# Prologue reshuffle: weight splits spread differently over the engines, folded-bias products moved in time, and the stack-filling DMAs put into a helper

A Trainium2 kernel in raw Bass, reviewed for correctness before it was run.

## The reference

~~~python
import numpy as np
import jax
import jax.numpy as jnp
def _softmax(x, axis=-1):
    return jax.nn.softmax(x, axis=axis)
def _gelu(x):
    return jax.nn.gelu(x, approximate=True)
def _silu(x):
    return jax.nn.silu(x)
def _sigmoid(x):
    return jax.nn.sigmoid(x)
def _layernorm(x, axis=-1, eps=1e-05):
    m = jnp.mean(x, axis=axis, keepdims=True)
    v = jnp.var(x, axis=axis, keepdims=True)
    return (x - m) / jnp.sqrt(v + eps)
def _scatter_add(tgt, idx, src, axis=0):
    return tgt.at[idx].add(src)
def _segment_sum(src, seg, n):
    return jax.ops.segment_sum(src, seg, n)
kernel_name = 'mk_adj_seq_d1_adj_r2_32b762'
def setup_inputs(seed: int=0):
    np.random.seed(seed)
    _w = jnp.asarray
    def _rec_inputs():
        import jax
        import jax.numpy as jnp
        _gk = jax.random.key(seed)
        x = -0.0005207 + 1.001 * jax.random.normal(jax.random.fold_in(_gk, 1), (32, 256, 256), jnp.float32)
        _w = (1.0 + jnp.arange(256, dtype=jnp.float32)) ** (-0.5)
        _w = _w / _w.mean()
        _pij = jnp.clip(0.0625 * _w[:, None] * _w[None, :], 0.0, 1.0)
        _a = jax.random.uniform(jax.random.fold_in(_gk, 2), (32, 256, 256)) < _pij
        adj = _a
        return (x, adj)
    x, adj = _rec_inputs()
    def _L0_gnn_setup():
        import jax, jax.numpy as jnp
        import numpy as np
        HIDDEN = 256
        HEADS = 8
        HEAD_DIM = HIDDEN // HEADS
        D_FF = 4 * HIDDEN
        NEG = -1000000000.0
        def _layernorm(x, g, b, eps=1e-05):
            mu = jnp.mean(x, axis=-1, keepdims=True)
            var = jnp.var(x, axis=-1, keepdims=True)
            return (x - mu) * jax.lax.rsqrt(var + eps) * g + b
        key = jax.random.key(seed)
        ks = jax.random.split(key, 16)
        B, S = (2, 1024)
        s = 1.0 / np.sqrt(HIDDEN)
        inp = {'x': jax.random.normal(ks[0], (B, S, HIDDEN), dtype=jnp.float32), 'adj_mask': jax.random.bernoulli(ks[1], 0.5, (B, S, S)), 'ln1_g': jnp.ones((HIDDEN,), jnp.float32), 'ln1_b': jnp.zeros((HIDDEN,), jnp.float32), 'ln2_g': jnp.ones((HIDDEN,), jnp.float32), 'ln2_b': jnp.zeros((HIDDEN,), jnp.float32), 'Wq': jax.random.uniform(ks[2], (HIDDEN, HIDDEN), jnp.float32, -s, s), 'bq': jnp.zeros((HIDDEN,), jnp.float32), 'Wk': jax.random.uniform(ks[3], (HIDDEN, HIDDEN), jnp.float32, -s, s), 'bk': jnp.zeros((HIDDEN,), jnp.float32), 'Wv': jax.random.uniform(ks[4], (HIDDEN, HIDDEN), jnp.float32, -s, s), 'bv': jnp.zeros((HIDDEN,), jnp.float32), 'Wo': jax.random.uniform(ks[5], (HIDDEN, HIDDEN), jnp.float32, -s, s), 'bo': jnp.zeros((HIDDEN,), jnp.float32), 'W1': jax.random.uniform(ks[6], (HIDDEN, D_FF), jnp.float32, -s, s), 'b1': jnp.zeros((D_FF,), jnp.float32), 'W2': jax.random.uniform(ks[7], (D_FF, HIDDEN), jnp.float32, -1.0 / np.sqrt(D_FF), 1.0 / np.sqrt(D_FF)), 'b2': jnp.zeros((HIDDEN,), jnp.float32)}
        return inp
    _L0_gnn_all = _L0_gnn_setup()
    _L0_gnn_in = {k: v for k, v in _L0_gnn_all.items() if k in ('ln1_g', 'ln1_b', 'ln2_g', 'ln2_b', 'Wq', 'bq', 'Wk', 'bk', 'Wv', 'bv', 'Wo', 'bo', 'W1', 'b1', 'W2', 'b2')}
    del _L0_gnn_all
    return {'x': x, 'adj': adj, 'L0_gnn_ln1_g': _L0_gnn_in['ln1_g'], 'L0_gnn_ln1_b': _L0_gnn_in['ln1_b'], 'L0_gnn_ln2_g': _L0_gnn_in['ln2_g'], 'L0_gnn_ln2_b': _L0_gnn_in['ln2_b'], 'L0_gnn_Wq': _L0_gnn_in['Wq'], 'L0_gnn_bq': _L0_gnn_in['bq'], 'L0_gnn_Wk': _L0_gnn_in['Wk'], 'L0_gnn_bk': _L0_gnn_in['bk'], 'L0_gnn_Wv': _L0_gnn_in['Wv'], 'L0_gnn_bv': _L0_gnn_in['bv'], 'L0_gnn_Wo': _L0_gnn_in['Wo'], 'L0_gnn_bo': _L0_gnn_in['bo'], 'L0_gnn_W1': _L0_gnn_in['W1'], 'L0_gnn_b1': _L0_gnn_in['b1'], 'L0_gnn_W2': _L0_gnn_in['W2'], 'L0_gnn_b2': _L0_gnn_in['b2']}
def reference(x, adj, L0_gnn_ln1_g, L0_gnn_ln1_b, L0_gnn_ln2_g, L0_gnn_ln2_b, L0_gnn_Wq, L0_gnn_bq, L0_gnn_Wk, L0_gnn_bk, L0_gnn_Wv, L0_gnn_bv, L0_gnn_Wo, L0_gnn_bo, L0_gnn_W1, L0_gnn_b1, L0_gnn_W2, L0_gnn_b2):
    import jax
    import jax.numpy as jnp
    def _L0_gnn_ref(x, adj_mask, ln1_g, ln1_b, ln2_g, ln2_b, Wq, bq, Wk, bk, Wv, bv, Wo, bo, W1, b1, W2, b2):
        import jax, jax.numpy as jnp
        import numpy as np
        HIDDEN = 256
        HEADS = 8
        HEAD_DIM = HIDDEN // HEADS
        D_FF = 4 * HIDDEN
        NEG = -1000000000.0
        def _layernorm(x, g, b, eps=1e-05):
            mu = jnp.mean(x, axis=-1, keepdims=True)
            var = jnp.var(x, axis=-1, keepdims=True)
            return (x - mu) * jax.lax.rsqrt(var + eps) * g + b
        B, S, H = x.shape
        nx = _layernorm(x, ln1_g, ln1_b)
        q = (nx @ Wq + bq).reshape(B, S, HEADS, HEAD_DIM)
        k = (nx @ Wk + bk).reshape(B, S, HEADS, HEAD_DIM)
        v = (nx @ Wv + bv).reshape(B, S, HEADS, HEAD_DIM)
        scores = jnp.einsum('bqhd,bkhd->bhqk', q, k) / np.sqrt(HEAD_DIM)
        scores = jnp.where(adj_mask[:, None, :, :], scores, NEG)
        attn = jax.nn.softmax(scores, axis=-1)
        out = jnp.einsum('bhqk,bkhd->bqhd', attn, v).reshape(B, S, H)
        out = out @ Wo + bo
        x = x + out
        nx = _layernorm(x, ln2_g, ln2_b)
        mlp = jax.nn.gelu(nx @ W1 + b1, approximate=False) @ W2 + b2
        return x + mlp
    x = _L0_gnn_ref(x, adj, L0_gnn_ln1_g, L0_gnn_ln1_b, L0_gnn_ln2_g, L0_gnn_ln2_b, L0_gnn_Wq, L0_gnn_bq, L0_gnn_Wk, L0_gnn_bk, L0_gnn_Wv, L0_gnn_bv, L0_gnn_Wo, L0_gnn_bo, L0_gnn_W1, L0_gnn_b1, L0_gnn_W2, L0_gnn_b2)
    return x
_drawn_inputs = setup_inputs
def setup_inputs(seed=0):
    import zlib
    import numpy as np
    out = dict(_drawn_inputs(seed))
    spreads = {'L0_gnn_ln1_g': (1.0, 0.6),
     'L0_gnn_ln1_b': (0.0, 0.1),
     'L0_gnn_ln2_g': (1.0, 0.2),
     'L0_gnn_ln2_b': (0.0, 0.381),
     'L0_gnn_bq': (0.0, 0.8),
     'L0_gnn_bk': (0.0, 0.8),
     'L0_gnn_bv': (0.0, 0.1),
     'L0_gnn_bo': (0.0, 0.1),
     'L0_gnn_b1': (0.0, 0.1),
     'L0_gnn_b2': (0.0, 0.1)}
    factors = {}
    for name, (base, spread) in spreads.items():
        noise = np.random.default_rng([zlib.crc32(name.encode()), seed]).standard_normal(out[name].shape)
        drawn = base * np.exp(spread * noise) if base else spread * noise
        out[name] = jnp.asarray(drawn.astype(out[name].dtype))
    for name, factor in factors.items():
        out[name] = (out[name] * factor).astype(out[name].dtype)
    return out
~~~

## The kernel before

This version passed the check below.

Parts that the change does not touch are left out, as marked.

~~~python
from contextlib import ExitStack
import concourse.bass as bass
from concourse import mybir
ALU = mybir.AluOpType
ACT = mybir.ActivationFunctionType
AX = mybir.AxisListType
F32 = mybir.dt.float32
F32R = mybir.dt.float32r
U8 = mybir.dt.uint8
P = 128
HEADS = 8
LN_EPS = 1e-5
MASKED = 1e30
HUGE = 3e38
DENSE_BANK = {
    "W2_0": 1, "W2_1": 2, "RT0": 0, "LN1T0": 1, "RT1": 0, "LN1T1": 1, "RT2": 0, "QK0": 1, "QK1": 2, "RT3": 0,
    "Wo0": 1, "QK2": 0, "Wo1": 2, "V0": 1, "V1": 2, "LN2T0": 1, "LN2T1": 2, "QK3": 0,
    "W1_0": 1, "W1_1": 2, "W1_2": 0, "W1_3": 1, "W1_4": 2, "W1_5": 0, "W1_6": 2, "W1_7": 0,
}
DENSE_BANKS = 3
COPIED_BY_ACT = (0, 2, 5, 7, 9, 11, 13, 15)
STEPS = 16
MLP_UNITS = (4, 4, 2, 2, 2, 2, 2, 1, 2, 2, 2, 1, 2, 1, 2, 1)
class Plan:
# ... lines 25 to 29 left out
    def units(self, j):
# ... lines 31 to 36 left out
        return [n for n in DENSE_BANK if there(n)]
    def bank(self, name):
        return DENSE_BANK[name]
    def uses(self, j, name, back=0):
# ... lines 41 to 51 left out
        return j * each + (before(first) + here - each * (first + back))
def wait(engine, semaphore, count):
    if isinstance(count, int) and count <= 0:
        return
    engine.wait_ge(semaphore, count)
def copied(step, by_act):
    return sum((s in COPIED_BY_ACT) == by_act for s in range(step + 1))
def gnn_block(nc, x, adj, columns, bo_row, b2_row, wq, wk, wv, wo, w1, w2, out):
    B, S, H = x.shape
    FF = w1.shape[1]
    HD = H // HEADS
    KC = H // P
    FC = FF // P
    GB = 2
    G = B // GB
    QT = S // P
    TOK = GB * S
    TILES = TOK // P
    QUADS = GB * KC
    assert (KC, FC, QT, HD, STEPS) == (2, 8, 2, 32, GB * HEADS)
    plan = Plan(G)
    SCALE = float(HD) ** -0.5
    STACK_DMAS = 2 * 4
# ... lines 75 to 77 left out
    with ExitStack() as ctx:
        def sb(name, shape, dt=F32):
            return ctx.enter_context(nc.sbuf_tensor(name, shape, dt))
        def psum(name):
            return ctx.enter_context(nc.psum_tensor(name, [P, 512], F32))
        def sem(name):
            return ctx.enter_context(nc.semaphore(name))
# ... lines 85 to 169 left out
        read = [sem(f"read{i}") for i in range(DENSE_BANKS)]
        def run(engine, body):
            lo, hi = plan.looped
            for j in range(lo):
                body(j)
            with engine.Fori(lo, hi) as j:
                body(j)
            for j in range(hi, G + 2):
                body(j)
        def carried(engine):
            engine.sem_inc(passed, 1)
        def wait_filled(engine, j, unit, back=0):
            wait(engine, filled[plan.bank(unit)], plan.uses(j, unit, back))
        def wait_free(engine, j, unit):
            wait(engine, read[plan.bank(unit)], plan.uses(j, unit) - 1)
        def wait_read(engine, j, unit, back=0):
            wait(engine, read[plan.bank(unit)], plan.uses(j, unit, back))
        def bank_of(unit):
            return dense[plan.bank(unit)]
        def chunks_of(unit):
            return bank_of(unit)[:].rearrange("p (k s) -> p k s", k=KC)
        def hid_lo_count(group, f):
            ready = (hid_lo_by_pool, hid_lo_by_dve)[f % 2]
            return ready, FC // 2 * group + f // 2 + 1
        block = ctx.enter_context(nc.Block())
        @block.sync
        def _(sp):
            sp.dma_start(norm1[:], x_dram[:, 0:TILES]).then_inc(x_ln1_in, 16)
            sp.dma_start(cols[:], columns).then_inc(consts_in, 16)
            sp.dma_start(bo_all[:], bo_row.partition_broadcast(P)).then_inc(consts_in, 16)
            sp.dma_start(b2_all[:], b2_row.partition_broadcast(P)).then_inc(consts_in, 16)
            for name, w in (("wq", wq), ("wk", wk), ("wv", wv), ("wo", wo), ("w1", w1), ("w2", w2)):
                sp.dma_start(raw[name], w.rearrange("(c p) n -> p c n", p=P)).then_inc(w_in[name], 16)
            def body(j):
                if plan.has(j, 1):
                    wait(sp, norm2_ready, TILES * (j - 1))
                    carried(sp)
                    wait(sp, result_seeded, j - 1)
                    carried(sp)
                    sp.dma_start(x_mid[:], x_dram[:, bass.ds((j - 1) * TILES, TILES)]).then_inc(x_mid_in, 16)
                if plan.has(j, 0):
                    wait(sp, mask_ready, j)
                    carried(sp)
                    sp.dma_start(adj_u8[:], adj_dram[:, bass.ds(j * TILES, TILES)]).then_inc(adj_in, 16)
                if plan.has(j, 2):
                    for u in range(GB):
                        wait_read(sp, j, f"W2_{u}")
                        carried(sp)
                        sp.dma_start(out_dram[:, bass.ds((j - 2) * TILES + QT * u, QT)],
                                     result[:, QT * u:QT * u + QT]).then_inc(stored, 16)
                if plan.has(j, -1):
                    wait_filled(sp, j, "LN1T1")
                    carried(sp)
                    sp.dma_start(norm1[:], x_dram[:, bass.ds((j + 1) * TILES, TILES)]).then_inc(x_ln1_in, 16)
                if plan.has(j, 0):
                    wait(sp, scores_ready, STEPS * j)
                    carried(sp)
                    for c in range(KC):
                        wait_read(sp, j, f"QK{2 * c}")
                        carried(sp)
                        wait_read(sp, j, f"QK{2 * c + 1}")
                        carried(sp)
                        for g in range(4):
                            for r, parts in enumerate((slice(0, 3, 2), slice(0, 4, 3), slice(1, 3, 1), slice(1, 4, 2))):
                                sp.dma_start(stack[HD * r:HD * r + HD, :, 4 * c + g].bitcast(F32),
                                             proj[HD * g:HD * g + HD, c, parts].bitcast(F32)
                                             ).then_inc(stacked[2 * c + g // 2], 16)
            run(sp, body)
            sp.wait_ge(stored, 16 * GB * G)
        @block.tensor
        def _(pe):
            def beta_products(bank, names, beta):
                column = 0
                for name in names:
                    pe.wait_ge(w_in[name], 16)
                    for m in range(split[name][0].shape[2] // P):
                        for k in range(KC):
                            last = pe.matmul(bank[:, column:column + 1], raw[name][:, k, P * m:P * m + P],
                                             cols[:, beta + k:beta + k + 1], start=(k == 0), stop=(k == KC - 1))
                        column += 1
                last.then_inc(bias_mm, 1)
            pe.wait_ge(consts_in, 16 * 3)
            beta_products(pv_bank, ("wq", "wk", "wv"), BE1)
            pe.wait_ge(ident_ready, 2)
            def three(bank, lhs, rhs, chunks, release=None):
                for c in chunks:
                    for n, (a, b) in enumerate(((0, 0), (0, 1), (1, 0))):
                        last = pe.matmul(bank, lhs(a, c), rhs(b, c), start=(c == 0 and n == 0),
                                         stop=(c == KC - 1 and n == 2))
                if release is not None and KC - 1 in chunks:
                    last.then_inc(release, 1)
            ln1 = (norm1_hi, norm1_lo)
            ln2 = (norm2_hi, norm2_lo)
            att = (attn_hi, attn_lo)
            hid = (hid_hi, hid_lo)
            def scores(a, t):
                b, h = t // HEADS, t % HEADS
                if t in (0, 2, 4, 6):
                    wait(pe, stacked[t // 2], 16 * STACK_DMAS * (a + 1))
                wait(pe, max_ready, 2 * (STEPS * a + t - 1))
                for q in range(QT):
                    last = pe.matmul(score_bank[t % 2][:, S * q:S * q + S],
                                     stack[:, 0, h, S * b + P * q:S * b + P * q + P],
                                     stack[:, 1, h, S * b:S * b + S], start=True, stop=True)
                last.then_inc(scores_ready, 1)
# ... lines 275 to 304 left out
            def turn_inverse(j, quad):
# ... lines 306 to 308 left out
                for q in range(QT):
                    last = pe.transpose(bank_of(unit)[:, P * q:P * q + P],
                                        inv_wide[:, q].rearrange("p g d -> p (g d)"), ident[:])
                last.then_inc(filled[plan.bank(unit)], 1)
            def mlp_out(j, n):
                half, piece, u = n // (2 * FC), n // 2 % FC, n % 2
# ... lines 315 to 325 left out
                if piece == FC - 1 and u == QT - 1:
                    last.then_inc(filled[plan.bank(unit)], 1)
            def turn_norm1(j, k):
                unit = f"LN1T{k}"
                wait_free(pe, j, unit)
                wait(pe, norm1_ready, TILES * (j + 1))
                for t in range(TILES):
                    last = pe.transpose(bank_of(unit)[:, P * t:P * t + P], norm1[:, t, P * k:P * k + P], ident[:])
                last.then_inc(filled[plan.bank(unit)], 1)
            def turn_norm2(j, b):
                unit = f"LN2T{b}"
                wait_free(pe, j, unit)
                for t in range(QT * b, QT * b + QT):
                    wait(pe, norm2_ready, TILES * (j - 1) + t + 1)
                    for k in range(KC):
                        last = pe.transpose(bank_of(unit)[:, S * k + P * (t % QT):S * k + P * (t % QT) + P],
                                            norm2[:, t, P * k:P * k + P], ident[:])
                last.then_inc(filled[plan.bank(unit)], 1)
            def project(j, m, chunks=range(KC)):
                unit, w, c = f"QK{m}", split["wk" if m % 2 else "wq"], m // 2
# ... lines 346 to 369 left out
            def mlp_in(j, f):
# ... lines 371 to 374 left out
                for n, (a, b, k) in enumerate([(a, 0, k) for k in range(KC) for a in (0, 1)] +
# ... lines 376 to 379 left out
                    last = pe.matmul(bank_of(unit)[:], w[a][:, k, P * f:P * f + P], ln2[b][:, k, :],
                                     start=(n == 0), stop=(n == 3 * KC - 1))
                last.then_inc(filled[plan.bank(unit)], 1)
            def body(j):
                now, before, two_before = plan.has(j, 0), plan.has(j, 1), plan.has(j, 2)
                if isinstance(j, int) and j == 0:
                    pe.wait_ge(weights_split, 3)
                if isinstance(j, int) and j == 1:
                    pe.wait_ge(biases_ready, 3)
                    pe.wait_ge(weights_split, 6)
                n = 0
                for t in range(STEPS):
                    if before and 2 <= t < STEPS - 2:
                        scores(j - 1, t + 2)
                    for i in range(MLP_UNITS[t]):
                        if i == MLP_UNITS[t] // 2 and before and t >= 2:
                            turn(j, t - 2)
                        if two_before:
                            mlp_out(j, n)
                        n += 1
                    if now and t in (10, 13):
                        turn_norm1(j, (t - 10) // 3)
                    if before and t % 4 == 3 and t > 3:
                        turn_inverse(j, (t - 7) // 4)
                        values(j, (t - 7) // 4)
                if before:
                    turn(j, 14)
                if now:
                    project(j, 0)
                if before:
                    turn(j, 15)
                if now:
                    project(j, 1)
                if before:
                    turn_inverse(j, 3)
                    values(j, 3)
# ... lines 416 to 427 left out
                if now:
                    project(j, 3, (1,))
                if isinstance(j, int) and j == 0:
                    beta_products(pt_bank[0], ("w1",), BE2)
                    pe.wait_ge(w_in["wo"], 16)
                    pe.wait_ge(bv_spread, 1)
                    for k in range(KC):
                        last = pe.matmul(pt_bank[1][:, 0:H], inv_t[:, 0, P * k:P * k + P], raw["wo"][:, k, :],
                                         start=(k == 0), stop=(k == KC - 1))
                    last.then_inc(bias_mm, 1)
                if now:
                    scores(j, 0)
                    scores(j, 1)
                for f in range(FC):
                    if now and f >= FC - 2:
                        scores(j, f - (FC - 2) + 2)
                    if before:
                        mlp_in(j, f)
            run(pe, body)
        @block.scalar
        def _(act):
            def exps(j, t):
                a = j - 1
                for q in range(QT):
                    wait(act, max_ready, 2 * (STEPS * a + t) + q + 1)
                    nc.scalar.activation(probs[:, t % 4, q, :], probs[:, t % 4, q, :], ACT.Exp,
                                         bias=neg_max[:, t, q:q + 1], scale=-1.0,
                                         accum_out=row_sum[:, t, q:q + 1]).then_inc(probs_ready, 1)
            def copy_turned(j, t):
                if t not in COPIED_BY_ACT:
                    return
                a = j - 1
                wait(act, pt_filled, STEPS * a + t + 1)
                wait(act, pv_done, QUADS * a + t // 4 - 1)
                nc.scalar.copy(probs_t[:, t % 8, :], pt_bank[t % 2][:]).then_inc(pt_by_act, 1)
            def copy_inverse(j, quad):
                unit = f"RT{quad}"
                wait_filled(act, j, unit)
                wait(act, attn_ready, QUADS * (j - 1) + quad - 1)
                nc.scalar.copy(inv_t[:, quad % 2, :], bank_of(unit)[:, 0:S]).then_inc(read[plan.bank(unit)], 1)
            def split_attn(j, quad):
                b, c = quad // KC, quad % KC
                if quad == 0 and plan.has(j, 2):
                    wait_filled(act, j, "W1_7", back=1)
                wait(act, attn_ready, QUADS * (j - 1) + quad + 1)
                nc.scalar.copy(attn_hi[:, c, S * b:S * b + S], attn[:, quad % 2, :]).then_inc(attn_hi_ready, 1)
            def split_norm1(j, k):
                wait_filled(act, j, f"LN1T{k}")
                if k == 0 and plan.has(j, 1):
                    wait_filled(act, j, "QK3", back=1)
                nc.scalar.copy(norm1_hi[:, k, :], bank_of(f"LN1T{k}")[:]).then_inc(norm1_hi_ready, 1)
            def split_norm2(j, b):
                wait_filled(act, j, f"LN2T{b}")
                if b == 0:
                    wait_filled(act, j, "Wo1")
                nc.scalar.copy(norm2_hi[:, :, S * b:S * b + S], chunks_of(f"LN2T{b}")).then_inc(norm2_hi_ready, 1)
            def split_proj(j, m):
                unit = f"QK{m}"
                wait_filled(act, j, unit)
                if m % 2 == 0:
                    wait(act, stacked[m], 16 * STACK_DMAS * j)
                    wait(act, stacked[m + 1], 16 * STACK_DMAS * j)
                nc.scalar.activation(proj[:, m // 2, 2 * (m % 2), :], bank_of(unit)[:], ACT.Identity,
                                     bias=qk_bias[:, 2 * (m % 2) + m // 2:2 * (m % 2) + m // 2 + 1],
                                     scale=1.0).then_inc(proj_hi_ready, 1)
            def copy_v(j, b):
                unit = f"V{b}"
                wait_filled(act, j, unit)
                wait(act, pv_done, QUADS * j)
                nc.scalar.copy(v_nat[:, b].rearrange("p t h -> p (t h)"),
                               bank_of(unit)[:]).then_inc(read[plan.bank(unit)], 1)
            def gelu(j, f):
                unit = f"W1_{f}"
                wait_filled(act, j, unit)
                lo_ready, count = hid_lo_count(j - 1, f)
                wait(act, lo_ready, count - 1)
                nc.scalar.activation(hidden[:, f % 2, :], bank_of(unit)[:], ACT.Gelu, bias=b1_col[:, f:f + 1],
                                     scale=1.0).then_inc(read[plan.bank(unit)], 1)
            def body(j):
                now, before = plan.has(j, 0), plan.has(j, 1)
                if isinstance(j, int) and j == 0:
                    act.wait_ge(biases_ready, 1)
                for t in range(STEPS):
                    if before:
                        if t == 0 and isinstance(j, int) and j == 1:
                            act.wait_ge(biases_ready, 3)
                        exps(j, t)
                        if t >= 2:
# ... lines 516 to 527 left out
                    split_proj(j, 0)
                    split_proj(j, 1)
                if before:
                    copy_inverse(j, 3)
                    split_attn(j, 3)
                if now:
                    split_proj(j, 2)
                    copy_v(j, 0)
                    copy_v(j, 1)
                if before:
                    split_norm2(j, 0)
                    split_norm2(j, 1)
                if now:
                    split_proj(j, 3)
                if isinstance(j, int) and j == 0:
                    for name in ("wo", "w2"):
                        act.wait_ge(w_in[name], 16)
                        nc.scalar.copy(split[name][0][:], raw[name]).then_inc(hi_by_act, 1)
                if before:
                    for f in range(FC):
                        gelu(j, f)
            run(act, body)
        @block.vector
        def _(dve):
            def split_weight(number, name, gain=None):
                hi, lo = split[name]
                dve.wait_ge(w_in[name], 16)
                if gain is None:
                    dve.wait_ge(hi_by_act, {"wo": 1, "w2": 2}[name])
                    nc.vector.tensor_tensor(lo[:], raw[name], hi[:].bitcast(F32), ALU.subtract).then_inc(weights_split, 1)
                    return
                for k in range(KC):
                    nc.vector.tensor_scalar(hi[:, k, :], raw[name][:, k, :], cols[:, gain + k:gain + k + 1], None,
                                            ALU.mult).then_inc(hi_by_dve, 1)
                for k in range(KC):
                    dve.wait_ge(hi_by_dve, KC * number + k + 1)
                    last = nc.vector.scalar_tensor_tensor(
                        out=lo[:, k, :], in0=raw[name][:, k, :], scalar=cols[:, gain + k:gain + k + 1],
                        in1=hi[:, k, :].bitcast(F32), op0=ALU.mult, op1=ALU.subtract)
                last.then_inc(weights_split, 1)
            def row_moments(stats, step, moments, ready, first, tiles, group):
                for t in range(first, first + tiles):
                    wait(dve, step, TILES * group + t + 1)
                    carried(dve)
                    last = nc.vector.bn_aggr(moments[:, t, :], stats[:, t, :])
                last.then_inc(ready, 1)
            def ln1_statistics(group, t):
                if t == 0:
                    wait(dve, x_ln1_in, 16 * (group + 1))
                nc.vector.bn_stats(stats1[:, t, :], norm1[:, t, :]).then_inc(stats1_step, 1)
                if t == TILES - 1:
                    row_moments(stats1, stats1_step, moments1, moments1_ready, 0, TILES, group)
            def ln2_normalise(j, b):
                for t in range(QT * b, QT * b + QT):
                    wait(dve, rstd2_ready, GB * (j - 1) + t // QT + 1)
                    nc.vector.tensor_scalar(norm2[:, t, :], x_mid[:, t, :], moments2[:, t, 0:1], rstd2[:, t:t + 1],
                                            ALU.subtract, ALU.mult).then_inc(norm2_ready, 1)
            def maxima(a, t):
                b = t // HEADS
# ... lines 587 to 594 left out
            def copy_turned(j, t):
# ... lines 596 to 599 left out
                wait(dve, pv_done, QUADS * a + t // 4 - 1)
                nc.vector.tensor_copy(probs_t[:, t % 8, :], pt_bank[t % 2][:]).then_inc(pt_by_dve, 1)
            def invert(j, quad):
                a = j - 1
                wait(dve, wide_ready, QUADS * a + quad)
                wait(dve, probs_ready, 2 * (STEPS * a + 4 * quad + 4))
                nc.vector.reciprocal(row_inv[:], row_sum[:, 4 * quad:4 * quad + 4, :]).then_inc(inv_ready, 1)
                if quad > 0:
                    wait_filled(dve, j, f"RT{quad - 1}")
                wait(dve, inv_ready, QUADS * a + quad + 1)
                nc.vector.tensor_copy(inv_wide[:], row_inv[:].rearrange("p g q -> p q g").unsqueeze(3)
                                      .broadcast_to([P, QT, 4, HD])).then_inc(wide_ready, 1)
            def normalise(j, quad):
                wait(dve, pv_done, QUADS * (j - 1) + quad + 1)
# ... lines 614 to 617 left out
                nc.vector.tensor_tensor(attn[:, quad % 2, :], pv_bank[:, S * (quad % 2):S * (quad % 2) + S],
                                        inv_t[:, quad % 2, :], ALU.mult).then_inc(attn_ready, 1)
            def split_attn(j, quad):
                b, c = quad // KC, quad % KC
                wait(dve, attn_ready, QUADS * (j - 1) + quad + 1)
                wait(dve, attn_hi_ready, QUADS * (j - 1) + quad + 1)
                nc.vector.tensor_tensor(attn_lo[:, c, S * b:S * b + S], attn[:, quad % 2, :],
                                        attn_hi[:, c, S * b:S * b + S].bitcast(F32),
                                        ALU.subtract).then_inc(attn_lo_by_dve, 1)
            def split_norm1(j, k):
                unit = f"LN1T{k}"
                wait(dve, norm1_hi_ready, KC * j + k + 1)
                nc.vector.tensor_tensor(norm1_lo[:, k, :], bank_of(unit)[:], norm1_hi[:, k, :].bitcast(F32),
                                        ALU.subtract).then_inc(read[plan.bank(unit)], 1)
            def split_norm2(j, b):
                unit = f"LN2T{b}"
                wait(dve, norm2_hi_ready, GB * (j - 1) + b + 1)
                nc.vector.tensor_tensor(norm2_lo[:, :, S * b:S * b + S], chunks_of(unit),
                                        norm2_hi[:, :, S * b:S * b + S].bitcast(F32),
                                        ALU.subtract).then_inc(read[plan.bank(unit)], 1)
            def split_proj(j, m):
                unit = f"QK{m}"
                wait(dve, proj_hi_ready, 4 * j + m + 1)
                nc.vector.scalar_tensor_tensor(
                    out=proj[:, m // 2, 2 * (m % 2) + 1, :], in0=bank_of(unit)[:],
                    scalar=qk_bias[:, 2 * (m % 2) + m // 2:2 * (m % 2) + m // 2 + 1],
                    in1=proj[:, m // 2, 2 * (m % 2), :].bitcast(F32), op0=ALU.add, op1=ALU.subtract).then_inc(read[plan.bank(unit)], 1)
            def add_attention(j, b):
                unit = f"Wo{b}"
                wait(dve, x_biased, j)
                wait_filled(dve, j, unit)
                tiles = x_mid[:, QT * b:QT * b + QT, :].rearrange("p t h -> p (t h)")
                nc.vector.tensor_tensor(tiles, bank_of(unit)[:], tiles, ALU.add).then_inc(read[plan.bank(unit)], 1)
                wait_read(dve, j, unit)
                for t in range(QT * b, QT * b + QT):
                    nc.vector.bn_stats(stats2[:, t, :], x_mid[:, t, :]).then_inc(stats2_step, 1)
                row_moments(stats2, stats2_step, moments2, moments2_ready, QT * b, QT, j - 1)
            def add_mlp(j, half):
# ... lines 656 to 658 left out
                tiles = result[:, QT * half:QT * half + QT, :].rearrange("p t h -> p (t h)")
                nc.vector.tensor_tensor(tiles, bank_of(unit)[:], tiles, ALU.add).then_inc(read[plan.bank(unit)], 1)
            def round_hidden(j, f):
                wait_read(dve, j, f"W1_{f}")
                nc.vector.tensor_copy(hid_hi[:, f, :], hidden[:, f % 2, :]).then_inc(hid_hi_ready, 1)
                if f % 2 == 1:
                    wait(dve, hid_hi_ready, FC * (j - 1) + f + 1)
                    nc.vector.tensor_tensor(hid_lo[:, f, :], hidden[:, f % 2, :], hid_hi[:, f, :].bitcast(F32),
                                            ALU.subtract).then_inc(hid_lo_by_dve, 1)
            def body(j):
                now, before, two_before = (plan.has(j, back) for back in (0, 1, 2))
# ... lines 670 to 682 left out
                        add_mlp(j, 0)
                if before:
                    invert(j, 3)
                    copy_turned(j, 14)
                if two_before:
                    add_mlp(j, 1)
                if before:
                    normalise(j, 2)
                if now:
                    split_proj(j, 0)
                if before:
                    split_attn(j, 2)
                    copy_turned(j, 15)
                if now:
                    split_proj(j, 1)
                if before:
                    normalise(j, 3)
                    split_attn(j, 3)
                    add_attention(j, 0)
                if now:
                    split_proj(j, 2)
                if before:
                    add_attention(j, 1)
                    ln2_normalise(j, 0)
                    ln2_normalise(j, 1)
                    split_norm2(j, 0)
                    split_norm2(j, 1)
                if now:
                    split_proj(j, 3)
                if isinstance(j, int) and j == 0:
                    dve.wait_ge(bias_mm, 2)
                    nc.vector.tensor_tensor(b1_col[:], pt_bank[0][:, 0:FC], cols[:, B1:B1 + FC],
                                            ALU.add).then_inc(biases_ready, 1)
                    dve.wait_ge(bias_mm, 3)
                    nc.vector.tensor_tensor(bo_all[:], pt_bank[1][:, 0:H], bo_all[:], ALU.add).then_inc(biases_ready, 1)
                    split_weight(3, "w1", G2)
                    split_weight(None, "wo")
                    split_weight(None, "w2")
                if now:
                    maxima(j, 0)
                    maxima(j, 1)
                for f in range(FC):
                    if before:
                        round_hidden(j, f)
                    if plan.has(j, -1) and 1 <= f <= TILES:
                        ln1_statistics(j + 1, f - 1)
                    if now and f >= FC - 2:
                        maxima(j, f - (FC - 2) + 2)
            for t in range(TILES):
                ln1_statistics(0, t)
            dve.wait_ge(consts_in, 16 * 3)
            split_weight(0, "wq", G1)
            split_weight(1, "wk", G1)
            dve.wait_ge(rstd1_ready, 1)
            for t in range(TILES):
                nc.vector.tensor_scalar(norm1[:, t, :], norm1[:, t, :], moments1[:, t, 0:1], rstd1[:, t:t + 1],
                                        ALU.subtract, ALU.mult).then_inc(norm1_ready, 1)
            split_weight(2, "wv", G1)
            dve.wait_ge(bias_mm, 1)
            nc.vector.tensor_tensor(bv_col[:], pv_bank[:, 4:4 + KC], cols[:, BV:BV + KC], ALU.add).then_inc(bv_ready, 1)
            nc.vector.tensor_tensor(qk_bias[:], pv_bank[:, 0:4], cols[:, BQ:BQ + 4], ALU.add).then_inc(biases_ready, 1)
            dve.wait_ge(bv_ready, 1)
            nc.vector.tensor_copy(inv_t[:, 0, :].rearrange("p (k m) -> p k m", k=KC),
                                  bv_col[:].unsqueeze(2).broadcast_to([P, KC, P])).then_inc(bv_spread, 1)
            run(dve, body)
        @block.gpsimd
        def _(pool):
            nc.gpsimd.memset(neg_half[:], -0.5).then_inc(half_ready, 1)
            nc.gpsimd.memset(ident[:], 0.0).then_inc(ident_ready, 1)
            pool.wait_ge(ident_ready, 1)
            nc.gpsimd.affine_select(out=ident[:], in_=ident[:], compare_op=ALU.not_equal, fill=1.0, base=0,
                                    pattern=[[-1, P]], channel_multiplier=1).then_inc(ident_ready, 1)
            pool.wait_ge(half_ready, 1)
            def inverse_deviation(moments, var, var_ready, rstd, ready, first, count, number):
                tiles = slice(first, first + count)
                carried(pool)
                nc.gpsimd.tensor_scalar(var[:, tiles], moments[:, tiles, 1], LN_EPS, 1.0, ALU.add,
                                        ALU.mult).then_inc(var_ready, 1)
                wait(pool, var_ready, number)
                nc.gpsimd.tensor_tensor(rstd[:, tiles], var[:, tiles], neg_half[:, tiles], ALU.pow).then_inc(ready, 1)
            def split_attn(j, c):
                wait(pool, attn_hi_ready, QUADS * (j - 1) + c + 1)
                nc.gpsimd.tensor_tensor(attn_lo[:, c, 0:S], attn[:, c, :], attn_hi[:, c, 0:S].bitcast(F32),
                                        ALU.subtract).then_inc(attn_lo_by_pool, 1)
            def body(j):
                now, before, two_before = (plan.has(j, back) for back in (0, 1, 2))
                if two_before:
                    wait(pool, stored, 16 * GB * (j - 2))
                    nc.gpsimd.tensor_tensor(result[:], x_mid[:], b2_all[:].unsqueeze(1).broadcast_to([P, TILES, H]),
                                            ALU.add).then_inc(result_seeded, 1)
                if now:
                    wait(pool, moments1_ready, j + 1)
                    inverse_deviation(moments1, var1, var1_ready, rstd1, rstd1_ready, 0, TILES, j + 1)
                    wait(pool, rstd1_ready, j + 1)
                    carried(pool)
                    for t in range(TILES) if not (isinstance(j, int) and j == 0) else ():
                        nc.gpsimd.tensor_scalar(norm1[:, t, :], norm1[:, t, :], moments1[:, t, 0:1],
                                                rstd1[:, t:t + 1], ALU.subtract, ALU.mult).then_inc(norm1_ready, 1)
                if before:
                    if isinstance(j, int) and j == 1:
                        pool.wait_ge(biases_ready, 3)
                    wait(pool, x_mid_in, 16 * j)
                    nc.gpsimd.tensor_tensor(x_mid[:], x_mid[:], bo_all[:].unsqueeze(1).broadcast_to([P, TILES, H]),
                                            ALU.add).then_inc(x_biased, 1)
                    for c in range(KC):
                        split_attn(j, c)
                if now:
                    wait(pool, adj_in, 16 * (j + 1))
                    wait(pool, max_ready, 2 * STEPS * j)
                    carried(pool)
                    nc.gpsimd.tensor_scalar(mask_add[:], adj_u8[:], -1.0, MASKED, ALU.add,
                                            ALU.mult).then_inc(mask_ready, 1)
                if before:
                    for b in range(GB):
                        wait(pool, moments2_ready, GB * (j - 1) + b + 1)
                        inverse_deviation(moments2, var2, var2_ready, rstd2, rstd2_ready, QT * b, QT,
                                          GB * (j - 1) + b + 1)
                    for f in range(0, FC, 2):
                        wait(pool, hid_hi_ready, FC * (j - 1) + f + 1)
                        nc.gpsimd.tensor_tensor(hid_lo[:, f, :], hidden[:, f % 2, :], hid_hi[:, f, :].bitcast(F32),
                                                ALU.subtract).then_inc(hid_lo_by_pool, 1)
            run(pool, body)
def columns_of(*vectors):
    import numpy as np
    return np.ascontiguousarray(np.concatenate([v.reshape(-1, P).T for v in vectors], axis=1))
def kernel(x, adj, L0_gnn_ln1_g, L0_gnn_ln1_b, L0_gnn_ln2_g, L0_gnn_ln2_b, L0_gnn_Wq, L0_gnn_bq, L0_gnn_Wk,
           L0_gnn_bk, L0_gnn_Wv, L0_gnn_bv, L0_gnn_Wo, L0_gnn_bo, L0_gnn_W1, L0_gnn_b1, L0_gnn_W2, L0_gnn_b2):
    import numpy as np
# ... lines 811 to 821 left out
    for name, a in inputs.items():
        a = np.ascontiguousarray(a)
        arrays[f"in_{name}"] = a
        args.append(nc.dram_tensor(f"in_{name}", a.shape, mybir.dt.from_np(a.dtype), kind="ExternalInput").ap())
    args.append(nc.dram_tensor("out", np.asarray(x).shape, F32, kind="ExternalOutput").ap())
# ... lines 827 to 829 left out
~~~

## The change

The change shortens the start of the kernel by taking work off the critical path of group 0. The query and key beta products stay in the prologue, while the value product moves into a gap in the tensor engine's first body. The normalisation of the first tiles runs ahead of the key and value weight splits. The output weight is rounded on the scalar engine at the start, the low halves of `wo` and `w2` move to gpsimd, and the `w1` split goes between two projection splits. The stack DMAs become a helper.

~~~diff
--- before.py
+++ after.py
@@ -190,8 +190,14 @@
             return bank_of(unit)[:].rearrange("p (k s) -> p k s", k=KC)
         def hid_lo_count(group, f):
             ready = (hid_lo_by_pool, hid_lo_by_dve)[f % 2]
             return ready, FC // 2 * group + f // 2 + 1
+        def fill_stack(engine, c):
+            for g in range(4):
+                for r, parts in enumerate((slice(0, 3, 2), slice(0, 4, 3), slice(1, 3, 1), slice(1, 4, 2))):
+                    engine.dma_start(stack[HD * r:HD * r + HD, :, 4 * c + g].bitcast(F32),
+                                     proj[HD * g:HD * g + HD, c, parts].bitcast(F32)
+                                     ).then_inc(stacked[2 * c + g // 2], 16)
         block = ctx.enter_context(nc.Block())
         @block.sync
         def _(sp):
             sp.dma_start(norm1[:], x_dram[:, 0:TILES]).then_inc(x_ln1_in, 16)
@@ -228,19 +234,14 @@
                         wait_read(sp, j, f"QK{2 * c}")
                         carried(sp)
                         wait_read(sp, j, f"QK{2 * c + 1}")
                         carried(sp)
-                        for g in range(4):
-                            for r, parts in enumerate((slice(0, 3, 2), slice(0, 4, 3), slice(1, 3, 1), slice(1, 4, 2))):
-                                sp.dma_start(stack[HD * r:HD * r + HD, :, 4 * c + g].bitcast(F32),
-                                             proj[HD * g:HD * g + HD, c, parts].bitcast(F32)
-                                             ).then_inc(stacked[2 * c + g // 2], 16)
+                        fill_stack(sp, c)
             run(sp, body)
             sp.wait_ge(stored, 16 * GB * G)
         @block.tensor
         def _(pe):
-            def beta_products(bank, names, beta):
-                column = 0
+            def beta_products(bank, names, beta, column=0):
                 for name in names:
                     pe.wait_ge(w_in[name], 16)
                     for m in range(split[name][0].shape[2] // P):
                         for k in range(KC):
@@ -248,9 +249,9 @@
                                              cols[:, beta + k:beta + k + 1], start=(k == 0), stop=(k == KC - 1))
                         column += 1
                 last.then_inc(bias_mm, 1)
             pe.wait_ge(consts_in, 16 * 3)
-            beta_products(pv_bank, ("wq", "wk", "wv"), BE1)
+            beta_products(pv_bank, ("wq", "wk"), BE1)
             pe.wait_ge(ident_ready, 2)
             def three(bank, lhs, rhs, chunks, release=None):
                 for c in chunks:
                     for n, (a, b) in enumerate(((0, 0), (0, 1), (1, 0))):
@@ -396,8 +397,10 @@
                             turn(j, t - 2)
                         if two_before:
                             mlp_out(j, n)
                         n += 1
+                    if t == 12 and isinstance(j, int) and j == 0:
+                        beta_products(pv_bank, ("wv",), BE1, column=4)
                     if now and t in (10, 13):
                         turn_norm1(j, (t - 10) // 3)
                     if before and t % 4 == 3 and t > 3:
                         turn_inverse(j, (t - 7) // 4)
@@ -445,8 +448,10 @@
                         mlp_in(j, f)
             run(pe, body)
         @block.scalar
         def _(act):
+            act.wait_ge(w_in["wo"], 16)
+            nc.scalar.copy(split["wo"][0][:], raw["wo"]).then_inc(hi_by_act, 1)
             def exps(j, t):
                 a = j - 1
                 for q in range(QT):
                     wait(act, max_ready, 2 * (STEPS * a + t) + q + 1)
@@ -539,24 +544,19 @@
                     split_norm2(j, 1)
                 if now:
                     split_proj(j, 3)
                 if isinstance(j, int) and j == 0:
-                    for name in ("wo", "w2"):
-                        act.wait_ge(w_in[name], 16)
-                        nc.scalar.copy(split[name][0][:], raw[name]).then_inc(hi_by_act, 1)
+                    act.wait_ge(w_in["w2"], 16)
+                    nc.scalar.copy(split["w2"][0][:], raw["w2"]).then_inc(hi_by_act, 1)
                 if before:
                     for f in range(FC):
                         gelu(j, f)
             run(act, body)
         @block.vector
         def _(dve):
-            def split_weight(number, name, gain=None):
+            def split_weight(number, name, gain):
                 hi, lo = split[name]
                 dve.wait_ge(w_in[name], 16)
-                if gain is None:
-                    dve.wait_ge(hi_by_act, {"wo": 1, "w2": 2}[name])
-                    nc.vector.tensor_tensor(lo[:], raw[name], hi[:].bitcast(F32), ALU.subtract).then_inc(weights_split, 1)
-                    return
                 for k in range(KC):
                     nc.vector.tensor_scalar(hi[:, k, :], raw[name][:, k, :], cols[:, gain + k:gain + k + 1], None,
                                             ALU.mult).then_inc(hi_by_dve, 1)
                 for k in range(KC):
@@ -694,8 +694,10 @@
                     split_attn(j, 2)
                     copy_turned(j, 15)
                 if now:
                     split_proj(j, 1)
+                if isinstance(j, int) and j == 0:
+                    split_weight(3, "w1", G2)
                 if before:
                     normalise(j, 3)
                     split_attn(j, 3)
                     add_attention(j, 0)
@@ -710,15 +712,19 @@
                 if now:
                     split_proj(j, 3)
                 if isinstance(j, int) and j == 0:
                     dve.wait_ge(bias_mm, 2)
+                    nc.vector.tensor_tensor(bv_col[:], pv_bank[:, 4:4 + KC], cols[:, BV:BV + KC],
+                                            ALU.add).then_inc(bv_ready, 1)
+                    dve.wait_ge(bv_ready, 1)
+                    nc.vector.tensor_copy(inv_t[:, 0, :].rearrange("p (k m) -> p k m", k=KC),
+                                          bv_col[:].unsqueeze(2).broadcast_to([P, KC, P])).then_inc(bv_spread, 1)
+                    dve.wait_ge(bias_mm, 3)
                     nc.vector.tensor_tensor(b1_col[:], pt_bank[0][:, 0:FC], cols[:, B1:B1 + FC],
                                             ALU.add).then_inc(biases_ready, 1)
-                    dve.wait_ge(bias_mm, 3)
+                    dve.wait_ge(bias_mm, 4)
                     nc.vector.tensor_tensor(bo_all[:], pt_bank[1][:, 0:H], bo_all[:], ALU.add).then_inc(biases_ready, 1)
-                    split_weight(3, "w1", G2)
-                    split_weight(None, "wo")
-                    split_weight(None, "w2")
+                    dve.wait_ge(weights_split, 5)
                 if now:
                     maxima(j, 0)
                     maxima(j, 1)
                 for f in range(FC):
@@ -731,20 +737,16 @@
             for t in range(TILES):
                 ln1_statistics(0, t)
             dve.wait_ge(consts_in, 16 * 3)
             split_weight(0, "wq", G1)
-            split_weight(1, "wk", G1)
             dve.wait_ge(rstd1_ready, 1)
             for t in range(TILES):
                 nc.vector.tensor_scalar(norm1[:, t, :], norm1[:, t, :], moments1[:, t, 0:1], rstd1[:, t:t + 1],
                                         ALU.subtract, ALU.mult).then_inc(norm1_ready, 1)
+            split_weight(1, "wk", G1)
             split_weight(2, "wv", G1)
             dve.wait_ge(bias_mm, 1)
-            nc.vector.tensor_tensor(bv_col[:], pv_bank[:, 4:4 + KC], cols[:, BV:BV + KC], ALU.add).then_inc(bv_ready, 1)
             nc.vector.tensor_tensor(qk_bias[:], pv_bank[:, 0:4], cols[:, BQ:BQ + 4], ALU.add).then_inc(biases_ready, 1)
-            dve.wait_ge(bv_ready, 1)
-            nc.vector.tensor_copy(inv_t[:, 0, :].rearrange("p (k m) -> p k m", k=KC),
-                                  bv_col[:].unsqueeze(2).broadcast_to([P, KC, P])).then_inc(bv_spread, 1)
             run(dve, body)
         @block.gpsimd
         def _(pool):
             nc.gpsimd.memset(neg_half[:], -0.5).then_inc(half_ready, 1)
@@ -791,8 +793,14 @@
                     wait(pool, max_ready, 2 * STEPS * j)
                     carried(pool)
                     nc.gpsimd.tensor_scalar(mask_add[:], adj_u8[:], -1.0, MASKED, ALU.add,
                                             ALU.mult).then_inc(mask_ready, 1)
+                if isinstance(j, int) and j == 0:
+                    pool.wait_ge(weights_split, 4)
+                    for number, name in enumerate(("wo", "w2")):
+                        pool.wait_ge(hi_by_act, number + 1)
+                        nc.gpsimd.tensor_tensor(split[name][1][:], raw[name], split[name][0][:].bitcast(F32),
+                                                ALU.subtract).then_inc(weights_split, 1)
                 if before:
                     for b in range(GB):
                         wait(pool, moments2_ready, GB * (j - 1) + b + 1)
                         inverse_deviation(moments2, var2, var2_ready, rstd2, rstd2_ready, QT * b, QT,
~~~

## The check

The check is the build for the chip, then a run in the instruction-level simulator with its race detector on. The run must end, and the outputs must be finite and agree with the reference within bounds. The ways it can end:

A. it passes
B. a data race: two accesses to the same memory (SBUF, PSUM or DRAM) that nothing orders, a PSUM bank conflict among them
C. a semaphore race: a wait that different increments can meet, or an increment or clear that is not ordered with a wait and can change what the wait sees
D. deadlock or hang: instructions wait on each other for ever, whether the build finds the cycle, the simulator stops, or the run times out
E. NaN or inf turns up in an output or on the way
F. wrong values: finite, but they differ from the reference by more than the check allows
G. a read of memory that was never written or still holds another tile's data, or an access out of bounds
H. the build refuses the kernel: no space, an operand or instruction that the hardware rules do not allow, or a check of the builder such as low-precision accumulation
I. the chip stops the program with an error

## The review, before the run

**Least trusted place: `pv_bank` at `t == 12` of body 0.** Before, one `beta_products` call wrote columns 0..5 and DVE read them all after `bias_mm` 1. Now PE writes columns 0..3 in the prologue and columns 4..5 later, through `beta_products(pv_bank, ("wv",), BE1, column=4)`. DVE reads columns 0..3 in between: `nc.vector.tensor_tensor(qk_bias[:], pv_bank[:, 0:4], ...)`.

The question is what orders that read before the second PE write. PE's waits in body 0 up to that point are:
- `weights_split` 3, which comes from the last `wv` split instruction. On DVE that stands before the `qk_bias` add.
- `norm1_ready` 4, incremented before the `wk` and `wv` splits.
- `wait_free` for LN1T0, the first use of dense bank 1 in body 0. The count is 0 and `wait` returns at once.
- `w_in["wv"]` 16, a DMA.

None comes after the `qk_bias` add. Its own increment, `biases_ready` 1, is waited on by ACT in body 0, but PE waits on `biases_ready` only at `j == 1`. The first PE wait that would cover the add is `turn_norm1(0, 1)`, which needs `read[1] >= 1` from DVE's `split_norm1`. That is at `t == 13`, one step too late.

So a VectorE read and a TensorE write on all four quadrants of one PSUM bank are unordered. The columns are disjoint (0..3 against 4..5). The Trainium skill's PSUM page says engines must be kept apart by bank and quadrant, and that disjoint columns still collide. Four fp32 transposes probably keep the two apart in time, but no semaphore does. A detector that orders by semaphores at bank level reports this.

**`bias_mm`.** PE increments for wq/wk, wv, w1 and bo, giving 1 to 4. DVE waits 1 for `qk_bias`, 2 for `bv_col`, 3 for `b1_col` and 4 for `bo_all`. These match.

**`bv_col` read of `pv_bank[:, 4:6]`.** It follows `bias_mm` 2. The next PE write to the bank is in body 1, after `biases_ready` 3. Safe.

**`inv_t`.** DVE writes it after `bv_ready`. PE waits `bv_spread` 1 before reading it. Safe.

**`weights_split`.** DVE gives 1..4 (wq, wk, wv, w1). Pool waits for 4, then gives 5 (wo) and 6 (w2) in order. The waits for 3, 5 and 6 each have one meaning.

**`hi_by_dve`.** The order wq, wk, wv, w1 is kept, so `KC * number + k + 1` still fits.

**`hi_by_act`.** ACT does wo, then w2. Pool waits 1, then 2.

**Raw weights.** Their allocation is not shown and they may share storage with later buffers. Before the first `maxima`, DVE holds `bias_mm` 4 and `weights_split` 5, which cover PE, ACT and Pool reads of raw `wo` and the late PE read of raw `wv`. Raw `w2` is released through `weights_split` 6, on which PE waits at `j == 1`. A buffer overlaying raw `wv` and written before `t == 12` would race, but nothing visible shows one.

**Deadlock.** Pool's wait for 4 needs DVE to pass `split_proj(0, 1)`. Pool has already given `rstd1_ready` and `mask_ready` by then. DVE's wait for 5 needs only Pool and ACT's early `wo` copy. PE's wait on `bv_spread` needs DVE past `split_proj(0, 3)`, whose bank PE has already filled. There is no cycle.

**Build rules and numerics.** Pool's subtract has the form already used for `hid_lo` and touches no PSUM. `fill_stack` issues the same DMAs in the same order. The arithmetic is unchanged.

The remaining doubt is whether the detector works by bank or by byte. By bytes alone the two accesses do not meet.

A 0.29, B 0.59, C 0.03, D 0.03, E 0.01, F 0.02, G 0.01, H 0.01, I 0.01
Forecast: B

## The result

The version failed with a data race.

~~~text
PsumBankConflict: PSUM bank conflict (core 0): PE WRITE(pv_bank) and the earlier DVE READ(pv_bank) both use PSUM bank 4, partitions 0-31, and nothing orders them: the earlier instruction is DVE instruction #25 and engine PE is only synchronized with DVE instructions through #24. Two engines may not access one 2048-byte PSUM bank within the same 32-partition quadrant at the same time, reads included and whether or not their bytes overlap (here partitions 0-127 on DVE and 0-127 on PE): the bank is one single-ported RAM per partition and the hardware does not arbitrate. On trn2 the NEFF runs to completion and NRT reports TRAINIUM_NC_ERROR_TYPE_PSUM_COLLISION (NRT_EXEC_COMPLETED_WITH_ERR, code 1004), a colliding read can return corrupted data and a colliding Activation or DVE write is mostly dropped; measured for every pairing of a PE write, an Activation read or write and a DVE read or write in one block, clean across quadrants and across banks. Order the two with a semaphore wait, or put them on different banks. (neuron-cc's scheduler fences such pairs, in a pass concourse does not run; Tile serializes the accesses to each PSUM bank.)
Prior Instruction I-4156 : DVE TensorTensor wait:S[bias_mm]>=1 out=[dt.float32@qk_bias_set:[[4, 128], [1, 4]]] in=[dt.float32@pv_bank_set:[[512, 128], [1, 4]], dt.float32@cols_set+8:[[22, 128], [1, 4]]] op=AluOpType.add  update:S[biases_ready]++1
Current Instruction I-431 :  PE Matmult wait:S[wv_in]>=16 out=[dt.float32@pv_bank_set+4:[[512, 128], [1, 1]]] in=[dt.float32@cols_set+2:[[22, 128], [1, 1]], dt.float32@probs_set+1024:[[2048, 128], [1, 128]]] start_tensor_calc=True stop_tensor_calc=False tile_size=(128, 128) tile_position=(0, 0) 
~~~

## The repair

A later version passed the same check. Against the failing version:

~~~diff
--- before.py
+++ after.py
@@ -234,19 +234,20 @@
                         wait_read(sp, j, f"QK{2 * c}")
                         carried(sp)
                         wait_read(sp, j, f"QK{2 * c + 1}")
                         carried(sp)
                         fill_stack(sp, c)
             run(sp, body)
             sp.wait_ge(stored, 16 * GB * G)
         @block.tensor
         def _(pe):
-            def beta_products(bank, names, beta, column=0):
+            def beta_products(bank, names, beta):
+                column = 0
                 for name in names:
                     pe.wait_ge(w_in[name], 16)
                     for m in range(split[name][0].shape[2] // P):
                         for k in range(KC):
                             last = pe.matmul(bank[:, column:column + 1], raw[name][:, k, P * m:P * m + P],
                                              cols[:, beta + k:beta + k + 1], start=(k == 0), stop=(k == KC - 1))
                         column += 1
                 last.then_inc(bias_mm, 1)
             pe.wait_ge(consts_in, 16 * 3)
@@ -393,19 +394,19 @@
                     if before and 2 <= t < STEPS - 2:
                         scores(j - 1, t + 2)
                     for i in range(MLP_UNITS[t]):
                         if i == MLP_UNITS[t] // 2 and before and t >= 2:
                             turn(j, t - 2)
                         if two_before:
                             mlp_out(j, n)
                         n += 1
                     if t == 12 and isinstance(j, int) and j == 0:
-                        beta_products(pv_bank, ("wv",), BE1, column=4)
+                        beta_products(score_bank[0], ("wv",), BE1)
                     if now and t in (10, 13):
                         turn_norm1(j, (t - 10) // 3)
                     if before and t % 4 == 3 and t > 3:
                         turn_inverse(j, (t - 7) // 4)
                         values(j, (t - 7) // 4)
                 if before:
                     turn(j, 14)
                 if now:
                     project(j, 0)
@@ -707,19 +708,19 @@
                     add_attention(j, 1)
                     ln2_normalise(j, 0)
                     ln2_normalise(j, 1)
                     split_norm2(j, 0)
                     split_norm2(j, 1)
                 if now:
                     split_proj(j, 3)
                 if isinstance(j, int) and j == 0:
                     dve.wait_ge(bias_mm, 2)
-                    nc.vector.tensor_tensor(bv_col[:], pv_bank[:, 4:4 + KC], cols[:, BV:BV + KC],
+                    nc.vector.tensor_tensor(bv_col[:], score_bank[0][:, 0:KC], cols[:, BV:BV + KC],
                                             ALU.add).then_inc(bv_ready, 1)
                     dve.wait_ge(bv_ready, 1)
                     nc.vector.tensor_copy(inv_t[:, 0, :].rearrange("p (k m) -> p k m", k=KC),
                                           bv_col[:].unsqueeze(2).broadcast_to([P, KC, P])).then_inc(bv_spread, 1)
                     dve.wait_ge(bias_mm, 3)
                     nc.vector.tensor_tensor(b1_col[:], pt_bank[0][:, 0:FC], cols[:, B1:B1 + FC],
                                             ALU.add).then_inc(biases_ready, 1)
                     dve.wait_ge(bias_mm, 4)
                     nc.vector.tensor_tensor(bo_all[:], pt_bank[1][:, 0:H], bo_all[:], ALU.add).then_inc(biases_ready, 1)
~~~

## Which parts matter

Each of these was run through the same check:

- only the part of the repair at lines 402 to 402 (from `beta_products(pv_bank, ("wv",), BE1, column=4)`) of the failing version: read memory that it had not written, or went out of bounds ("RuntimeError: Attempt to read data for psum tensor pv_bank (id: 5) accessed memory that's uninitialized")
- only the part of the repair at lines 716 to 716 (from `nc.vector.tensor_tensor(bv_col[:], pv_bank[:, 4:4 + KC], cols[:, BV:BV`) of the failing version: failed with a data race, as before
- the repair without its part at lines 243 to 243 (from `def beta_products(bank, names, beta, column=0):`) of the failing version: passed the check
- the repair without its part at lines 716 to 716 (from `nc.vector.tensor_tensor(bv_col[:], pv_bank[:, 4:4 + KC], cols[:, BV:BV`) of the failing version: read memory that it had not written, or went out of bounds ("RuntimeError: Attempt to read data for psum tensor pv_bank (id: 5) accessed memory that's uninitialized")

## Why

**The fault.** The change splits one group of products in `pv_bank` into two. `beta_products(pv_bank, ("wq", "wk"), BE1)` fills columns 0 to 3 in the prologue. `beta_products(pv_bank, ("wv",), BE1, column=4)` writes columns 4 and 5 at `t == 12` of PE's body 0. Between the two, DVE reads the bank: `nc.vector.tensor_tensor(qk_bias[:], pv_bank[:, 0:4], ...)`. Nothing makes PE wait for that read.

Before the change, PE wrote all six columns in one call and DVE read them after `bias_mm` 1. PE's next write to the bank came after its wait for `biases_ready` 3 at `j == 1`, so the read was covered.

**The numbers in the message.** DVE's engine instructions count out as follows:
- 4 `bn_stats` and 4 `bn_aggr`, up to 8.
- 4 for the `wq` split, up to 12.
- 4 for `norm1`, up to 16.
- 4 for the `wk` split, up to 20.
- 4 for the `wv` split, up to 24.

Number 25 is the `qk_bias` add. This fits the printed prior instruction, which waits on `S[bias_mm]>=1` and updates `biases_ready`. Number 24 raises `weights_split` to 3, which is what PE waits for at the start of body 0. PE is therefore "only synchronized with DVE instructions through #24".

No later PE wait before `t == 12` reaches number 25. `norm1_ready` 4 comes from number 16, and `turn_norm1(0, 0)` is the first use of its dense bank. The printed matmul waits only on `S[wv_in]>=16`, a DMA. Its output is `pv_bank_set+4` with `stop_tensor_calc=False`, which is column 4 with `k == 0`, the first write of the moved call. The columns differ from the ones read, but the checker's rule is per bank and quadrant.

**The repair.** Two lines carry it. The `wv` product goes to `score_bank[0]`, and the `bv_col` add reads `score_bank[0][:, 0:KC]`. PE then writes nothing more into `pv_bank` until body 1, where its wait for `biases_ready` 3 covers the `qk_bias` read.

This is a cure, not a silencer, because the new place is ordered on both sides:
- DVE reads it after `bias_mm` 2, which the `wv` product gives.
- PE writes `score_bank[0]` again in `scores(j, 0)`. Before that, in the same body 0, it waits on `bv_spread` 1, which DVE gives after the `bv_col` add.
- No earlier use of `score_bank[0]` is visible in body 0.

**What the runs of parts show.** Moving only the write leaves DVE reading columns of `pv_bank` that nobody filled, and the run stops on uninitialised PSUM. Moving only the read gives the data race as before. Without the edit to the signature of `beta_products` the repair still passes, so dropping `column=0` is tidying.

The rest of the change stays in the passing version, including `fill_stack`, the early `wo` copy, the normalisation ahead of the `wk` split, the gpsimd splits, the `w1` split's new place and the new `bias_mm` counts. None of it is at fault.

**Other repairs.** A `pe.wait_ge(biases_ready, 1)` before the moved call would name the missing order directly. From PE, DVE's add needs only the prologue's `bias_mm` 1, so no cycle is visible. It is not run.

**Not settled.** No run shows how near in time the two accesses come.

## On a chip

It can do harm: the Trainium skill's PSUM page reports that a VectorE read overlapping a TensorE write in one bank and quadrant, disjoint columns included, raises a collision error with status 1004 and mostly gives the reader wrong data, here `qk_bias`. Whether the two overlap on a given run is not shown, since PE has four transposes to issue between its release by `weights_split` 3 and the matmul.

## The review in hindsight

The review named the fault and the letter. The decisive step was listing PE's waits in body 0 up to `t == 12` and asking what stands behind each: `weights_split` 3 "comes from the last `wv` split instruction. On DVE that stands before the `qk_bias` add." The tool's #24 and #25 are those two instructions. It also found that `turn_norm1(0, 1)` at `t == 13` would have been the first covering wait, one step too late.

It kept 0.29 for a pass on the doubt "whether the detector works by bank or by byte". The PSUM page it cites already treats disjoint columns of one bank and quadrant as a collision, and the message shows that the checker does too. The other buffers and counts it cleared gave no trouble in the repaired version, which keeps them, except that the `bv_col` add now reads `score_bank[0]` instead of `pv_bank`.

## What to carry to other kernels

When a group of writes into one PSUM bank is split in time, list the reads that now fall between the parts, and find the semaphore that makes the later writer wait for each one. Disjoint columns do not help, because the conflict is by bank and quadrant. A wait on the reader's engine covers that engine's instructions at most up to the one that gave the increment, so count whether the read stands before or after it. When the write moves to another bank, move its reader too: each half alone failed here.
